# A change to a kernel

A Trainium2 kernel in raw Bass. Each change is traced through the code before it is run; then its result is given, and at the end why.

## The inputs

From the reference program:

~~~python
kernel_name = 'mk_dlrm_tower_d1_rec_r8_547c8e'
~~~

The reference program's inputs, by name, type and shape:

~~~text
r_bottom_output: float32 [512, 128]
ids: int32 [512, 26]
tbl_0: float32 [125000, 128]
tbl_1: float32 [1000, 128]
tbl_2: float32 [1000, 128]
tbl_3: float32 [12500, 128]
tbl_4: float32 [1000, 128]
tbl_5: float32 [12500, 128]
tbl_6: float32 [12500, 128]
tbl_7: float32 [12500, 128]
tbl_8: float32 [1250, 128]
tbl_9: float32 [12500, 128]
tbl_10: float32 [12500, 128]
tbl_11: float32 [12500, 128]
tbl_12: float32 [1250, 128]
tbl_13: float32 [1250, 128]
tbl_14: float32 [12500, 128]
tbl_15: float32 [1250, 128]
tbl_16: float32 [1000, 128]
tbl_17: float32 [1000, 128]
tbl_18: float32 [1000, 128]
tbl_19: float32 [1250, 128]
tbl_20: float32 [1000, 128]
tbl_21: float32 [1000, 128]
tbl_22: float32 [1250, 128]
tbl_23: float32 [1250, 128]
tbl_24: float32 [1000, 128]
tbl_25: float32 [1000, 128]
W_top1: float32 [479, 512]
b_top1: float32 [512]
W_top2: float32 [512, 256]
b_top2: float32 [256]
W_top3: float32 [256, 1]
~~~

## The kernel

This version passes the check below.

~~~python
from contextlib import ExitStack
import concourse.bass as bass
from concourse import mybir
F32 = mybir.dt.float32
F32R = mybir.dt.float32r
I32 = mybir.dt.int32
I16 = mybir.dt.int16
ALU = mybir.AluOpType
ACT = mybir.ActivationFunctionType
B = 512
D = 128
TABLES = 26
NF = TABLES + 1
LANES = 128
TILES = B // LANES
Q = 4
QP = 32
FP = 28
U = LANES // Q
LOOKED_UP = [1, 2, 4, 8, 16, 17, 18, 12, 20, 21, 24, 25]
LONG = [8, 12]
NL = len(LOOKED_UP)
GATHERED = [i for i in range(TABLES) if i not in LOOKED_UP]
NG = len(GATHERED)
SLOTS = [i + 1 for i in GATHERED + LOOKED_UP] + [0]
GROUP = 4
GROUPS = [range(a, min(a + GROUP, NG)) for a in range(0, NG, GROUP)]
TURNS = len(GROUPS)
FIRST_TILES = 3
KP = 125
KCS = (8, 10)
MAX_KC = max(KCS)
MAX_HALF = MAX_KC // 2
SPREAD = 112
DELTAS = NF // 2
ZG = 9
ZC = NF // ZG
ZK = ZG * DELTAS
H1, H2 = 512, 256
M1, M2 = H1 // 128, H2 // 128
UNIT = 16
UNITS = U // UNIT
BANKS = 2
GPS = 3
TOP = 3
LOOK = 4
WARM_UP = 3
WARM_ON = 2
OH_RING = 4
PARTS = 2
PART = B // PARTS
HL_RING = 2
LAST = TILES - 1
RAW_RING = 4
FIRST = 4
FAR_RING = 3
def group(t, g):
    slots = GROUPS[g]
    return range(slots[0], NG + 1) if g == TURNS - 1 and t >= FIRST_TILES else slots
def looked_up(j):
    return FIRST_TILES * LANES if j == 0 else B
def slot_of(j):
    return NG + j
def chunks(j):
    return KCS[1] if LOOKED_UP[j] in LONG else KCS[0]
def base_column(j):
    return 1 if LOOKED_UP[j] in LONG else 0
def work_order():
    order = []
    behind = {2: (0, 0), 3: (0, 1), 5: (0, 2), 6: (0, 3), 7: (1, 0), 8: (1, 1)}
    order += [("compare", 0, 0)]
    for j in range(NL - 2):
        order += [("compare", j + 1, 0), ("look", j, 0)]
        if j in behind:
            order.append(("turn", *behind[j]))
    order.append(("compare", NL - 1, 0))
    order += [("part", NL - 2, 0), ("part", NL - 2, 1), ("part", NL - 1, 0), ("part", NL - 1, 1), ("turn", 1, 2),
              ("bottom", 0, 0), ("turn", 1, 3), ("gram", 0), ("turn", 2, 0), ("part", NL - 2, 2), ("part", NL - 2, 3),
              ("part", NL - 1, 2), ("part", NL - 1, 3), ("pairs", 0), ("bottom", 0, 1), ("gram", 1), ("turn", 2, 1),
              ("l1", 0, 0), ("l1", 0, 1), ("turn", 2, 2), ("l1", 0, 2), ("l1", 0, 3), ("turn", 2, 3), ("pairs", 1),
              ("bottom", 1, 0), ("l2", 0), ("gram", 2), ("bottom", 1, 1), ("l1", 1, 0), ("l1", 1, 1), ("turn", 3, 0),
              ("l1", 1, 2), ("l1", 1, 3), ("pairs", 2), ("turn", 3, 1), ("l2", 1), ("bottom", 2, 0), ("bottom", 2, 1),
              ("l1", 2, 0), ("l1", 2, 1), ("turn", 3, 2), ("turn", 3, 3), ("bottom", 3, 0), ("gram", 3), ("l1", 2, 2),
              ("l1", 2, 3), ("l2", 2), ("pairs", 3), ("bottom", 3, 1), ("l1", 3, 0), ("l1", 3, 1), ("columns", 0),
              ("l1", 3, 2), ("l1", 3, 3), ("l2", 3, 0), ("l2", 3, 1), ("l3", 3)]
    order = [step if len(step) == 3 else (*step, 0) for step in order]
    return order
ORDER = work_order()
USES = [s for s in ORDER if s[0] in ("turn", "pairs", "l2", "columns", "l3")]
def bank(step, i, part=0):
    return USES.index((step, i, part)) % BANKS
def gram_bank(t, unit):
    return (UNITS * t + unit) % GPS
def top_bank(n):
    return GPS + (n + 1) % TOP
def look_bank(j):
    return (j - NL + 2) % LOOK
def spread_bank(j):
    return LOOK + j if j < 2 else look_bank(j)
def part_bank(j, samples):
    return look_bank(j) + 2 * samples
def paired(j):
    return j % 2 == 1
def by_act(j):
    return 0 < j < NL - 2 and (paired(j) or j >= FIRST)
def act_made(j):
    return sum(by_act(i) for i in range(j + 1))
def turn_count(t, g):
    return TURNS * t + g + 1
def tower(nc, bottom, ids, ids_t, ids_16, tables, w1, b1, w2, b2, b2_row, w3, w3_row, out):
    ctx = ExitStack()
    with ctx:
        def sb(name, shape, dt=F32):
            return ctx.enter_context(nc.sbuf_tensor(name, shape, dt))
        def sem(name):
            return ctx.enter_context(nc.semaphore(name))
        with (nc.sbuf_tensor("ids_b", [128, NL - FIRST, B], I16) as ids_b, nc.sbuf_tensor("far", [KP, FAR_RING, B], F32) as far,
              nc.sbuf_tensor("away", [KP, B], F32) as away, nc.sbuf_tensor("idt_h", [NL, B], I16) as idt_h,
              nc.sbuf_tensor("idt_i", [NL, B], I32) as idt_i, nc.sbuf_tensor("idt", [128, B], F32R) as idt,
              nc.sbuf_tensor("pick", [128, FIRST], F32R) as pick):
            pass
        gram = sb("gram", [128, 2, NF, U])
        pairs = sb("pairs", [128, NF - 1 + DELTAS, QP])
        zt = sb("zt", [ZK, 2, ZC, LANES])
        h1 = sb("h1", [128, 2, M1, LANES])
        h2 = sb("h2", [128, M2, LANES])
        biased = sb("biased", [128, H2])
        weighted = sb("weighted", [128, H2])
        z = sb("z", [128, NF * DELTAS])
        y = sb("y", [128, LAST])
        y_rows = sb("y_rows", [LAST, LANES])
        y_last = sb("y_last", [1, LANES])
        ids_sb = sb("ids_sb", [128, TILES * TABLES], I32)
        bot = sb("bot", [128, B])
        rows = sb("rows", [128, TILES, NG + 1, D])
        emb = sb("emb", [128, TILES, LANES, FP])
        raw = sb("raw", [KP, RAW_RING, MAX_KC * D])
        hi = sb("hi", [KP, HL_RING, MAX_KC * D], F32R)
        lo = sb("lo", [KP, HL_RING, MAX_KC * D], F32R)
        onehot = sb("onehot", [KP, OH_RING, MAX_HALF, B], F32R)
        row_i = sb("row_i", [KP, len(KCS)], I32)
        scrap = sb("scrap", [KP, 1])
        neg_row = sb("neg_row", [KP, len(KCS)])
        ident = sb("ident", [128, 128])
        w1z = sb("w1z", [ZK, ZC, H1])
        w1b = sb("w1b", [128, H1])
        w2_sb = sb("w2_sb", [128, M1, H2])
        w3_sb = sb("w3_sb", [128, M2])
        b1_sb = sb("b1_sb", [128, M1])
        b2_sb = sb("b2_sb", [128, M2])
        w3_rows = sb("w3_rows", [128, H2])
        b2_rows = sb("b2_rows", [128, H2])
        ring = ctx.enter_context(nc.psum_tensor("ring", [128, BANKS, 512], F32))
        acc = ctx.enter_context(nc.psum_tensor("acc", [128, GPS + TOP, 512], F32))
        ids_in = sem("ids_in")
        bot_in = sem("bot_in")
        w1z_in = sem("w1z_in")
        w2_in = sem("w2_in")
        w1b_in = sem("w1b_in")
        first_raw_in = sem("first_raw_in")
        raw_in = [sem(f"raw_in{k}") for k in range(RAW_RING)]
        rows_in = [[sem(f"rows_in{t}_{g}") for g in range(TURNS)] for t in range(TILES)]
        out_done = sem("out_done")
        ident_set = sem("ident_set")
        ones_set = sem("ones_set")
        row_set = sem("row_set")
        row_ready = sem("row_ready")
        hi_ready = sem("hi_ready")
        lo_ready = sem("lo_ready")
        idb_in = [sem(f"idb_in{k}") for k in range((NL - FIRST) // 2)]
        idt_in = sem("idt_in")
        idt_zero = sem("idt_zero")
        idt_ready = sem("idt_ready")
        idt_stored = sem("idt_stored")
        pick_ready = sem("pick_ready")
        first_ready = sem("first_ready")
        ids_spread = sem("ids_spread")
        far_ready = sem("far_ready")
        away_ready = sem("away_ready")
        oh_dve = sem("oh_dve")
        oh_first = sem("oh_first")
        oh_act = sem("oh_act")
        oh_late = sem("oh_late")
        oh_used = sem("oh_used")
        part_done = sem("part_done")
        emb_part = sem("emb_part")
        turned = sem("turned")
        emb_look = sem("emb_look")
        emb_bot = sem("emb_bot")
        emb_turned = sem("emb_turned")
        gram_done = sem("gram_done")
        cut_act = sem("cut_act")
        cut_dve = sem("cut_dve")
        pairs_ready = sem("pairs_ready")
        z_ready = sem("z_ready")
        pairs_done = sem("pairs_done")
        zt_ready = sem("zt_ready")
        l1_done = sem("l1_done")
        h1_ready = sem("h1_ready")
        l2_done = sem("l2_done")
        h2_act = sem("h2_act")
        h2_dve = sem("h2_dve")
        h2_biased = sem("h2_biased")
        y_ready = sem("y_ready")
        y_turned = sem("y_turned")
        y_copied = sem("y_copied")
        l3_done = sem("l3_done")
        y_last_ready = sem("y_last_ready")
        block = ctx.enter_context(nc.Block())
        @block.sync
        def _(sp):
            def load_rows(j, c0, c1, landed):
                table = tables[LOOKED_UP[j]].rearrange("(p k) d -> p (k d)", k=chunks(j))
                for p0, p1 in ((0, SPREAD), (SPREAD, KP)):
                    sp.dma_start(raw[p0:p1, j % RAW_RING, c0 * D:c1 * D],
                                 table[p0:p1, c0 * D:c1 * D]).then_inc(landed, 16)
            def load_ids(k):
                sp.dma_start(ids_b[:, 2 * k:2 * k + 2, :].rearrange("p j b -> p (j b)"),
                             ids_16[FIRST + 2 * k:FIRST + 2 * k + 2, :].rearrange("j b -> (j b)").unsqueeze(0)
                             .broadcast_to([128, 2 * B])).then_inc(idb_in[k], 16)
            sp.dma_start(idt_i[:], ids_t).then_inc(idt_in, 16)
            load_rows(0, 0, chunks(0) // 2, first_raw_in)
            load_rows(0, chunks(0) // 2, chunks(0), raw_in[0])
            load_rows(1, 0, chunks(1), raw_in[1])
            load_rows(2, 0, chunks(2), raw_in[2])
            load_rows(3, 0, chunks(3), raw_in[3])
            sp.wait_ge(idt_stored, 16)
            load_ids(0)
            for j in range(RAW_RING, NL):
                sp.wait_ge(lo_ready, 2 * (j - RAW_RING + 1))
                load_rows(j, 0, chunks(j), raw_in[j % RAW_RING])
                if j % 2 and (j - 3) // 2 < len(idb_in):
                    load_ids((j - 3) // 2)
                if j == NL // 2 - 2:
                    sp.dma_start(bot[:], bottom).then_inc(bot_in, 16)
            sp.wait_ge(oh_used, 2 * (NL - 4))
            sp.dma_start(w1b[:], w1[ZC * ZK:, :]).then_inc(w1b_in, 16)
            sp.dma_start(b1_sb[:], b1).then_inc(w1z_in, 16)
            sp.dma_start(b2_sb[:], b2).then_inc(w2_in, 16)
            sp.dma_start(w3_sb[:], w3).then_inc(w2_in, 16)
            sp.dma_start(b2_rows[:], b2_row.broadcast_to([128, H2])).then_inc(w2_in, 16)
            sp.dma_start(w3_rows[:], w3_row.broadcast_to([128, H2])).then_inc(w2_in, 16)
            sp.dma_start(w1z[:, 0, :], w1[0:ZK, :]).then_inc(w1z_in, 16)
            sp.wait_ge(oh_used, 2 * (NL - 3))
            for c in range(1, ZC):
                sp.dma_start(w1z[:, c, :], w1[c * ZK:(c + 1) * ZK, :]).then_inc(w1z_in, 16)
            sp.wait_ge(oh_used, 2 * (NL - 3) + 1)
            sp.dma_start(w2_sb[:], w2.rearrange("(c k) n -> k c n", c=M1)).then_inc(w2_in, 16)
            sp.wait_ge(y_copied, 1)
            sp.dma_start(out[0:LAST * LANES, :].rearrange("(t p) o -> t (p o)", p=LANES), y_rows[:]).then_inc(out_done, 16)
            sp.wait_ge(y_last_ready, 1)
            sp.dma_start(out[LAST * LANES:, :].rearrange("b o -> o b"), y_last[:]).then_inc(out_done, 16)
            sp.wait_ge(out_done, 16 * 2)
        @block.gpsimd
        def _(pool):
            for a, n in enumerate(KCS):
                nc.gpsimd.iota(row_i[:, a:a + 1], pattern=[[1, 1]], base=0, channel_multiplier=n).then_inc(row_set, 1)
            pool.wait_ge(ones_set, 1)
            nc.gpsimd.affine_select(out=ident[:], in_=ident[:], compare_op=ALU.is_equal, fill=0.0, base=0,
                                    pattern=[[-1, 128]], channel_multiplier=1).then_inc(ident_set, 1)
            pool.wait_ge(ids_in, 16)
            for t in range(TILES):
                for g in range(TURNS):
                    for slot in group(t, g):
                        table = (GATHERED + LOOKED_UP)[slot]
                        col = t * TABLES + table
                        nc.gpsimd.indirect_dma_start(
                            out=rows[:, t, slot, :], out_offset=None, in_=tables[table],
                            in_offset=bass.IndirectOffsetOnAxis(ap=ids_sb[:, col:col + 1], axis=0),
                        ).then_inc(rows_in[t][g], 16)
        @block.scalar
        def _(act):
            def split(j, half=0):
                if j >= HL_RING:
                    act.wait_ge(oh_used, 2 * (j - HL_RING + 1))
                if j == 0:
                    each = chunks(0) // 2 * D
                    act.wait_ge(raw_in[0] if half else first_raw_in, 32)
                    part = slice(half * each, (half + 1) * each)
                    nc.scalar.copy(hi[:, 0, part], raw[:, 0, part]).then_inc(hi_ready, 1)
                    return
                act.wait_ge(raw_in[j % RAW_RING], 32 * (j // RAW_RING + 1))
                nc.scalar.copy(hi[:, j % HL_RING, 0:chunks(j) * D], raw[:, j % RAW_RING, 0:chunks(j) * D]
                               ).then_inc(hi_ready, 2)
            def difference(j):
                if j < FIRST:
                    act.wait_ge(ids_spread, j + 1)
                    of = acc[0:KP, spread_bank(j), 0:looked_up(j)]
                else:
                    act.wait_ge(idb_in[(j - FIRST) // 2], 16)
                    of = ids_b[0:KP, j - FIRST, :]
                if j >= FAR_RING:
                    act.wait_ge(oh_dve, 2 * (j - FAR_RING + 1))
                c = base_column(j)
                nc.scalar.activation(far[:, j % FAR_RING, 0:looked_up(j)], of, ACT.Identity,
                                     bias=neg_row[:, c:c + 1]).then_inc(far_ready, 1)
            act.dma_start(ids_sb[:], ids).then_inc(ids_in, 16)
            act.wait_ge(row_ready, 1)
            nc.scalar.activation(scrap[:], neg_row[:, 0:1], ACT.Abs)
            for step, t, part in ORDER:
                if step == "compare":
                    if t == 0:
                        difference(0)
                        act.wait_ge(idt_ready, 1)
                        act.dma_start(ids_16, idt_h[:]).then_inc(idt_stored, 16)
                        split(0, 0)
                        difference(1)
                        split(0, 1)
                    elif t < HL_RING:
                        split(t)
                    if by_act(t):
                        if act_made(t) > 1:
                            act.wait_ge(oh_act, act_made(t) - 1)
                        act.wait_ge(far_ready, t + 1)
                        nc.scalar.activation(away[:], far[:, t % FAR_RING, :], ACT.Abs).then_inc(away_ready, 1)
                        act.wait_ge(away_ready, act_made(t))
                        n = 2 * t
                        if n >= OH_RING:
                            act.wait_ge(oh_used, n - OH_RING + 1)
                        nc.scalar.activation(onehot[:, n % OH_RING, 0, :], away[:], ACT.Relu,
                                             bias=1.0, scale=-1.0).then_inc(oh_act, 1)
                    if 0 < t < NL - 1:
                        difference(t + 1)
                elif step == "look":
                    if t + HL_RING < NL:
                        split(t + HL_RING)
                    if paired(t):
                        first, b = slot_of(t - 1), look_bank(t - 1)
                        act.wait_ge(oh_used, 2 * (t + 1))
                        tiles = FIRST_TILES if t == 1 else TILES
                        nc.scalar.copy(emb[:, 0:tiles, :, first:first + 2],
                                       acc[:, b:b + 2, 0:tiles * LANES].rearrange("d j (t p) -> d t p j", t=tiles)
                                       ).then_inc(emb_look, 1 if t == 1 else 2)
                        if t == 1:
                            nc.scalar.copy(emb[:, tiles:, :, first + 1],
                                           acc[:, b + 1, tiles * LANES:].rearrange("d (t p) -> d t p", p=LANES)
                                           ).then_inc(emb_look, 1)
                    if t == NL // 2:
                        act.wait_ge(bot_in, 16)
                        nc.scalar.copy(emb[:, :, :, NF - 1].rearrange("d t (u q) -> d t q u", q=Q),
                                       bot[:].rearrange("d (t q u) -> d t q u", t=TILES, q=Q)).then_inc(emb_bot, 1)
                elif step == "part":
                    samples, half = divmod(part, 2)
                    if (t, part) == (NL - 2, 1):
                        act.wait_ge(part_done, 1)
                        nc.scalar.copy(emb[:, 0:TILES // PARTS, :, slot_of(t)],
                                       acc[:, part_bank(t, 0), 0:PART].rearrange("d (t p) -> d t p", p=LANES)
                                       ).then_inc(emb_part, 1)
                    if (t, half) == (NL - 1, 1):
                        if samples == 0:
                            act.wait_ge(part_done, 2)
                            for i in range(TILES // PARTS):
                                nc.scalar.copy(emb[:, i, :, slot_of(t)],
                                               acc[:, part_bank(t, 0), i * LANES:(i + 1) * LANES]).then_inc(emb_part, 1)
                            continue
                        first, b = slot_of(NL - 2), part_bank(NL - 2, samples)
                        act.wait_ge(part_done, samples + 2)
                        nc.scalar.copy(emb[:, samples * TILES // PARTS:(samples + 1) * TILES // PARTS, :, first:first + 2],
                                       acc[:, b:b + 2, 0:PART].rearrange("d j (t p) -> d t p j", p=LANES)
                                       ).then_inc(emb_part, 1)
                elif step == "turn":
                    act.wait_ge(turned, turn_count(t, part))
                    b = bank(step, t, part)
                    slots = group(t, part)
                    n = len(slots)
                    nc.scalar.copy(emb[:, t, :, slots[0]:slots[0] + n],
                                   ring[:, b, 0:n * LANES].rearrange("d (p f) -> d p f", f=n)
                                   ).then_inc(emb_turned, 1)
                elif step == "gram":
                    if t >= 2:
                        act.wait_ge(pairs_ready, 2 * (t - 1))
                    act.wait_ge(gram_done, t * UNITS + 1)
                    nc.scalar.copy(gram[:, t % 2, :, 0:UNIT].rearrange("p g u -> p u g"),
                                   acc[:, gram_bank(t, 0), 0:UNIT * NF].rearrange("p (u g) -> p u g", g=NF)
                                   ).then_inc(cut_act, 1)
                elif step == "pairs":
                    if t >= 2:
                        act.wait_ge(l1_done, 2 * (t - 1))
                    act.wait_ge(pairs_done, t + 1)
                    b = bank(step, t)
                    nc.scalar.copy(zt[:, t % 2, :, :], ring[0:ZK, b, 0:ZC * LANES].rearrange("k (c p) -> k c p", c=ZC)
                                   ).then_inc(zt_ready, 1)
                elif step == "l1":
                    if t == 0:
                        act.wait_ge(w1z_in, 16 * (ZC + 1))
                    if t >= 2:
                        act.wait_ge(l2_done, t - 1)
                    half, m = divmod(part, M1 // 2)
                    if m == 0:
                        continue
                    act.wait_ge(l1_done, 2 * t + half + 1)
                    for n in range(M1 // 2):
                        m = M1 // 2 * half + n
                        nc.scalar.activation(h1[:, t % 2, m, :], acc[:, top_bank(2 * t + half), n * LANES:(n + 1) * LANES],
                                             ACT.Relu, bias=b1_sb[:, m:m + 1]).then_inc(h1_ready, 1)
                elif step == "l2" and (t, part) == (LAST, 0):
                    b = bank(step, t, part)
                    act.wait_ge(w2_in, 16 * 5)
                    act.wait_ge(l2_done, LAST + 1)
                    nc.scalar.activation(h2[:, 0, :], ring[:, b, 0:LANES], ACT.Relu,
                                         bias=b2_sb[:, 0:1]).then_inc(h2_act, 1)
                elif step == "columns":
                    act.wait_ge(y_turned, 1)
                    nc.scalar.copy(y_rows[:], ring[0:LAST, bank(step, t), 0:LANES]).then_inc(y_copied, 1)
                elif step == "l3":
                    act.wait_ge(l3_done, 1)
                    nc.scalar.copy(y_last[:], ring[0:1, bank(step, t), 0:LANES]).then_inc(y_last_ready, 1)
        @block.vector
        def _(dve):
            nc.vector.memset(ident[:], 1.0).then_inc(ones_set, 1)
            nc.vector.memset(idt[:].bitcast(F32), 0.0).then_inc(idt_zero, 1)
            dve.wait_ge(row_set, len(KCS))
            nc.vector.tensor_scalar(neg_row[:], row_i[:], -1.0, None, ALU.mult).then_inc(row_ready, 1)
            dve.wait_ge(ident_set, 1)
            nc.vector.tensor_copy(pick[:], ident[:, 0:FIRST]).then_inc(pick_ready, 1)
            dve.wait_ge(idt_in, 16)
            dve.wait_ge(idt_zero, 1)
            nc.vector.tensor_copy(idt[0:NL, :], idt_i[:]).then_inc(first_ready, 1)
            nc.vector.tensor_copy(idt_h[:], idt_i[:]).then_inc(idt_ready, 1)
            def rest(t, half):
                start, end = half * chunks(t) // 2 * D, (half + 1) * chunks(t) // 2 * D
                dve.wait_ge(hi_ready, 2 * t + half + 1)
                if t >= HL_RING:
                    dve.wait_ge(oh_used, 2 * (t - HL_RING + 1))
                nc.vector.tensor_tensor(lo[:, t % HL_RING, start:end], raw[:, t % RAW_RING, start:end],
                                        hi[:, t % HL_RING, start:end].bitcast(F32),
                                        ALU.subtract).then_inc(lo_ready, 1)
            for step, t, part in ORDER:
                if step == "compare":
                    dve.wait_ge(far_ready, t + 1)
                    for half in range(2):
                        n = 2 * t + half
                        if n >= OH_RING:
                            dve.wait_ge(oh_used, n - OH_RING + 1)
                        for k in range(1 if by_act(t) and half == 0 else 0, chunks(t) // 2):
                            c = half * chunks(t) // 2 + k
                            of = slice(0, looked_up(t) if t < NL - 2 else PART)
                            ins = nc.vector.tensor_scalar(onehot[:, n % OH_RING, k, of], far[:, t % FAR_RING, of], float(c),
                                                          None, ALU.is_equal)
                            if n == 0 and k < chunks(t) // 2 - 1:
                                ins.then_inc(oh_first, 1)
                        ins.then_inc(oh_dve, 1)
                        rest(t, half)
                    if t == NL - 1:
                        for n in range(2 * (NL - 2), 2 * NL):
                            j, half = divmod(n, 2)
                            for k in range(chunks(j) // 2):
                                c = half * chunks(j) // 2 + k
                                ins = nc.vector.tensor_scalar(onehot[:, n % OH_RING, k, PART:], far[:, j % FAR_RING, PART:],
                                                              float(c), None, ALU.is_equal)
                            ins.then_inc(oh_late, 1)
                elif step == "gram":
                    if t >= 2:
                        dve.wait_ge(pairs_ready, 2 * (t - 1))
                    dve.wait_ge(gram_done, t * UNITS + 2)
                    nc.vector.tensor_copy(gram[:, t % 2, :, UNIT:2 * UNIT].rearrange("p g u -> p u g"),
                                          acc[:, gram_bank(t, 1), 0:UNIT * NF].rearrange("p (u g) -> p u g", g=NF)
                                          ).then_inc(cut_dve, 1)
                    dve.wait_ge(cut_dve, t + 1)
                    dve.wait_ge(cut_act, t + 1)
                    if t:
                        dve.wait_ge(z_ready, t)
                    nc.vector.transpose(pairs[:, 0:NF - 1, :], gram[:, t % 2, 1:NF, :]).then_inc(pairs_ready, 1)
                    nc.vector.transpose(pairs[:, NF - 1:, :], gram[:, t % 2, 0:DELTAS, :]).then_inc(pairs_ready, 1)
                    dve.wait_ge(pairs_ready, 2 * (t + 1))
                    if t:
                        dve.wait_ge(pairs_done, t)
                    start = pairs[:, 0, 0:1]
                    picked = bass.AP(start.tensor, start.offset, [list(start.ap[0]), [QP + 1, NF], [QP, DELTAS]])
                    nc.vector.tensor_copy(z[:].rearrange("p (g e) -> p g e", g=NF), picked).then_inc(z_ready, 1)
                elif step == "l2" and t < LAST:
                    if t == 0:
                        dve.wait_ge(w2_in, 16 * 5)
                    if t:
                        dve.wait_ge(y_ready, t)
                    dve.wait_ge(l2_done, t + 1)
                    nc.vector.tensor_tensor(biased[:], ring[:, bank(step, t), 0:H2], b2_rows[:],
                                            ALU.add).then_inc(h2_biased, 1)
                    dve.wait_ge(h2_biased, t + 1)
                    nc.vector.scalar_tensor_tensor(weighted[:], biased[:], 0.0, w3_rows[:], ALU.max, ALU.mult,
                                                   accum_out=y[:, t:t + 1]).then_inc(y_ready, 1)
                elif step == "l2" and part == 1:
                    dve.wait_ge(l2_done, LAST + 2)
                    nc.vector.tensor_scalar(h2[:, 1, :], ring[:, bank(step, t, 1), 0:LANES],
                                            b2_sb[:, 1:2], 0.0, ALU.add, ALU.max).then_inc(h2_dve, 1)
        @block.tensor
        def _(pe):
            def wait_emptied(step, t, part=0):
                n = USES.index((step, t, part))
                if n < BANKS:
                    return
                was, i, g = USES[n - BANKS]
                if was == "turn":
                    pe.wait_ge(emb_turned, turn_count(i, g))
                elif was == "pairs":
                    pe.wait_ge(zt_ready, i + 1)
                elif was == "l2" and i < LAST:
                    pe.wait_ge(h2_biased, i + 1)
                elif was == "l2":
                    pe.wait_ge(h2_dve if g else h2_act, 1)
                elif was == "columns":
                    pe.wait_ge(y_copied, 1)
            def warm(count):
                for n in range(count):
                    nc.tensor.matmul(acc[:, look_bank(0), 0:LANES], ident[:], ident[:], start=True, stop=True)
            pe.wait_ge(ident_set, 1)
            warm(WARM_UP)
            for step, t, part in ORDER:
                b = bank(step, t, part) if step in ("turn", "pairs", "l2", "columns", "l3") else None
                if step == "compare":
                    if t > 0:
                        continue
                    pe.wait_ge(pick_ready, 1)
                    pe.wait_ge(first_ready, 1)
                    for n in range(FIRST):
                        nc.tensor.matmul(acc[:, spread_bank(n), 0:looked_up(n)], pick[:, n:n + 1].broadcast_to([128, 128]),
                                         idt[:, 0:looked_up(n)], start=True, stop=True).then_inc(ids_spread, 1)
                    warm(WARM_ON)
                elif step == "look":
                    if t >= LOOK:
                        pe.wait_ge(emb_look, (t - LOOK) // 2 * 2 + 2)
                    for half in range(2):
                        n = 2 * t + half
                        if n > 0:
                            pe.wait_ge(oh_dve, n + 1)
                        pe.wait_ge(hi_ready, n + 1)
                        for part_of in (hi, lo):
                            if part_of is lo:
                                pe.wait_ge(lo_ready, n + 1)
                            each = chunks(t) // 2
                            for i in range(each):
                                if n == 0 and part_of is hi:
                                    if i < each - 1:
                                        pe.wait_ge(oh_first, i + 1)
                                    else:
                                        pe.wait_ge(oh_dve, 1)
                                k = (i + 1) % each if half == 0 and by_act(t) else i
                                c = each * half + k
                                if part_of is hi and c == 0 and by_act(t):
                                    pe.wait_ge(oh_act, act_made(t))
                                mm = nc.tensor.matmul(acc[:, look_bank(t), 0:looked_up(t)], part_of[:, t % HL_RING, c * D:(c + 1) * D],
                                                      onehot[:, n % OH_RING, k, 0:looked_up(t)],
                                                      start=(half == 0 and i == 0 and part_of is hi),
                                                      stop=(half == 1 and i == each - 1 and part_of is lo))
                        mm.then_inc(oh_used, 1)
                elif step == "part":
                    samples, half = divmod(part, 2)
                    b = part_bank(t, samples)
                    if half == 0:
                        pe.wait_ge(emb_look, NL - 4 + 2 * samples)
                    n = 2 * t + half
                    if samples == 0:
                        pe.wait_ge(oh_dve, n + 1)
                        pe.wait_ge(hi_ready, n + 1)
                    else:
                        pe.wait_ge(oh_late, n - 2 * (NL - 2) + 1)
                    each = chunks(t) // 2
                    for part_of in (hi, lo):
                        if samples == 0 and part_of is lo:
                            pe.wait_ge(lo_ready, n + 1)
                        for i in range(each):
                            k = (i + 1) % each if half == 0 and by_act(t) else i
                            c = each * half + k
                            if samples == 0 and part_of is hi and c == 0 and by_act(t):
                                pe.wait_ge(oh_act, act_made(t))
                            mm = nc.tensor.matmul(acc[:, b, 0:PART], part_of[:, t % HL_RING, c * D:(c + 1) * D],
                                                  onehot[:, n % OH_RING, k, samples * PART:(samples + 1) * PART],
                                                  start=(half == 0 and i == 0 and part_of is hi),
                                                  stop=(half == 1 and i == each - 1 and part_of is lo))
                    if (t, half) == (NL - 1, 1) or (t, part) == (NL - 2, 1):
                        mm.then_inc(part_done, 1)
                elif step == "turn":
                    wait_emptied(step, t, part)
                    slots = group(t, part)
                    pe.wait_ge(rows_in[t][part], 16 * len(slots))
                    turn = ring[:, b, 0:len(slots) * LANES].rearrange("d (p f) -> d p f", f=len(slots))
                    for n, slot in enumerate(slots):
                        mm = nc.tensor.transpose(turn[:, :, n], rows[:, t, slot, :],
                                                 ident[:])
                    mm.then_inc(turned, 1)
                elif step == "gram":
                    if t == 0:
                        pe.wait_ge(emb_bot, 1)
                    pe.wait_ge(emb_part, t + 2 if t < TILES // PARTS else 4)
                    pe.wait_ge(emb_turned, turn_count(t, TURNS - 1))
                    for k in range(U):
                        unit, at = divmod(k, UNIT)
                        n = UNITS * t + unit
                        if n == 1 and at == 0:
                            pe.wait_ge(emb_part, 3)
                        if n == GPS - 1 and at == 0:
                            pe.wait_ge(emb_part, 4)
                        if n >= GPS and at == 0:
                            i, half = divmod(n - GPS, UNITS)
                            pe.wait_ge(cut_dve if half else cut_act, i + 1)
                        for q in range(Q):
                            one = emb[:, t, Q * k + q, 0:NF]
                            mm = nc.tensor.matmul(acc[QP * q:QP * q + NF, gram_bank(t, unit), at * NF:(at + 1) * NF],
                                                  one, one, start=True, stop=True)
                        if at == UNIT - 1:
                            mm.then_inc(gram_done, 1)
                elif step == "pairs":
                    wait_emptied(step, t)
                    pe.wait_ge(z_ready, t + 1)
                    for c in range(ZC):
                        mm = nc.tensor.transpose(ring[0:ZK, b, c * LANES:(c + 1) * LANES],
                                                 z[:, c * ZK:(c + 1) * ZK], ident[:])
                    mm.then_inc(pairs_done, 1)
                elif step == "bottom":
                    n = 2 * t + part
                    if n == 0:
                        pe.wait_ge(w1b_in, 16)
                    if n == 2:
                        pe.wait_ge(emb_part, 4)
                    if n >= TOP:
                        pe.wait_ge(h1_ready, M1 // 2 * (n - TOP + 1))
                    for m in range(M1 // 2):
                        c = M1 // 2 * part + m
                        nc.tensor.matmul(acc[:, top_bank(n), m * LANES:(m + 1) * LANES], w1b[:, c * 128:(c + 1) * 128],
                                         bot[:, t * LANES:(t + 1) * LANES], start=(m == 0), stop=False)
                elif step == "l1":
                    half, m = divmod(part, M1 // 2)
                    if part == 0:
                        pe.wait_ge(zt_ready, t + 1)
                    if t == 0 and part == 0:
                        pe.wait_ge(w1z_in, 16 * (ZC + 1))
                    for c in range(ZC):
                        mm = nc.tensor.matmul(acc[:, top_bank(2 * t + half), m * LANES:(m + 1) * LANES],
                                              w1z[:, c, part * 128:(part + 1) * 128], zt[:, t % 2, c, :],
                                              start=False, stop=(m == M1 // 2 - 1 and c == ZC - 1))
                    if part % 2:
                        mm.then_inc(l1_done, 1)
                elif step == "l2" and t < LAST:
                    wait_emptied(step, t)
                    if t == 0:
                        pe.wait_ge(w2_in, 16 * 5)
                    for k in range(M1):
                        pe.wait_ge(h1_ready, M1 * t + k + 1)
                        mm = nc.tensor.matmul(ring[:, b, 0:H2], h1[:, t % 2, k, :], w2_sb[:, k, :], start=(k == 0),
                                              stop=(k == M1 - 1))
                    mm.then_inc(l2_done, 1)
                elif step == "l2":
                    if part == 0:
                        wait_emptied(step, t, 0)
                        wait_emptied(step, t, 1)
                        turns = [(0, 0), (1, 0), (0, 1), (1, 1), (2, 0), (3, 0)]
                    else:
                        turns = [(2, 1), (3, 1)]
                    for k, m in turns:
                        if m == 0:
                            pe.wait_ge(h1_ready, M1 * t + k + 1)
                        mm = nc.tensor.matmul(ring[:, bank(step, t, m), 0:LANES], w2_sb[:, k, m * 128:(m + 1) * 128],
                                              h1[:, t % 2, k, :], start=(k == 0), stop=(k == M1 - 1))
                    mm.then_inc(l2_done, 1)
                elif step == "columns":
                    wait_emptied(step, t)
                    pe.wait_ge(y_ready, LAST)
                    nc.tensor.transpose(ring[0:LAST, b, 0:LANES], y[:], ident[:]).then_inc(y_turned, 1)
                elif step == "l3":
                    wait_emptied(step, t)
                    for k in range(M2):
                        pe.wait_ge(h2_dve if k else h2_act, 1)
                        mm = nc.tensor.matmul(ring[0:1, b, 0:LANES], w3_sb[:, k:k + 1], h2[:, k, :],
                                              start=(k == 0), stop=(k == M2 - 1))
                    mm.then_inc(l3_done, 1)
def pair_rows():
    rows = []
    for g in range(NF):
        for delta in range(1, DELTAS + 1):
            i, j = sorted((SLOTS[g], SLOTS[(g + delta) % NF]))
            rows.append(i * (2 * NF - i - 1) // 2 + j - i - 1)
    return rows
def kernel(**inputs):
    import numpy as np
    import concourse.bacc as bacc
    from concourse.bass_utils import run_bass_kernel_spmd
    nc = bacc.Bacc("TRN2", target_bir_lowering=False, num_devices=1)
    arrays = {}
    def given(name, array):
        array = np.ascontiguousarray(array)
        arrays[name] = array
        return nc.dram_tensor(name, array.shape, mybir.dt.from_np(array.dtype), kind="ExternalInput").ap()
    w1 = np.asarray(inputs["W_top1"])
    order = pair_rows() + list(range(NF * DELTAS, w1.shape[0]))
    ids = np.asarray(inputs["ids"]).reshape(TILES, Q, U, TABLES).transpose(0, 2, 1, 3).reshape(TILES, LANES, TABLES)
    bottom_d = given("bottom_t", np.asarray(inputs["r_bottom_output"]).T)
    ids_d = given("ids", ids.transpose(1, 0, 2).reshape(LANES, TILES * TABLES))
    ids_t_d = given("ids_t", ids.reshape(B, TABLES).T[LOOKED_UP])
    ids_16_d = nc.dram_tensor("ids_16", (NL, B), I16, kind="Internal").ap()
    tables_d = [given(f"tbl_{i}", inputs[f"tbl_{i}"]) for i in range(TABLES)]
    w1_d = given("w1", w1[order])
    b1_d = given("b1", np.asarray(inputs["b_top1"]).reshape(M1, 128).T)
    w2_d = given("w2", inputs["W_top2"])
    b2_d = given("b2", np.asarray(inputs["b_top2"]).reshape(M2, 128).T)
    b2_row_d = given("b2_row", np.asarray(inputs["b_top2"]).reshape(1, H2))
    w3_row_d = given("w3_row", np.asarray(inputs["W_top3"]).reshape(1, H2))
    w3_d = given("w3", np.asarray(inputs["W_top3"]).reshape(M2, 128).T)
    out_d = nc.dram_tensor("out", (B, 1), F32, kind="ExternalOutput").ap()
    tower(nc, bottom_d, ids_d, ids_t_d, ids_16_d, tables_d, w1_d, b1_d, w2_d, b2_d, b2_row_d, w3_d, w3_row_d, out_d)
    return run_bass_kernel_spmd(nc, [arrays], core_ids=[0]).results[0]["out"]
~~~

## The check

Each version is built for the chip and then run in the instruction-level simulator with its race detector on. The run must end, and the outputs must be finite and agree with the reference within bounds. A version can fail by a data race, a semaphore race, a deadlock, NaN or inf, wrong values, a read of memory that it has not written, or a refusal by the build. The simulator fills memory that was never written with NaN and refuses most reads of bytes that still belong to an earlier tile.

## Change 1, to the kernel above

~~~diff
--- before.py
+++ after.py
@@ -41,8 +41,8 @@
 UNIT = 16
 UNITS = U // UNIT
 BANKS = 2
-GPS = 3
-TOP = 3
+GPS = 2
+TOP = 4
 LOOK = 4
 WARM_UP = 3
 WARM_ON = 2
@@ -89,10 +89,8 @@
 USES = [s for s in ORDER if s[0] in ("turn", "pairs", "l2", "columns", "l3")]
 def bank(step, i, part=0):
     return USES.index((step, i, part)) % BANKS
-def gram_bank(t, unit):
-    return (UNITS * t + unit) % GPS
 def top_bank(n):
-    return GPS + (n + 1) % TOP
+    return GPS + (n + 2) % TOP
 def look_bank(j):
     return (j - NL + 2) % LOOK
 def spread_bank(j):
@@ -119,14 +117,12 @@
               nc.sbuf_tensor("idt_i", [NL, B], I32) as idt_i, nc.sbuf_tensor("idt", [128, B], F32R) as idt,
               nc.sbuf_tensor("pick", [128, FIRST], F32R) as pick):
             pass
-        gram = sb("gram", [128, 2, NF, U])
         pairs = sb("pairs", [128, NF - 1 + DELTAS, QP])
         zt = sb("zt", [ZK, 2, ZC, LANES])
         h1 = sb("h1", [128, 2, M1, LANES])
         h2 = sb("h2", [128, M2, LANES])
         biased = sb("biased", [128, H2])
         weighted = sb("weighted", [128, H2])
-        z = sb("z", [128, NF * DELTAS])
         y = sb("y", [128, LAST])
         y_rows = sb("y_rows", [LAST, LANES])
         y_last = sb("y_last", [1, LANES])
@@ -189,10 +185,7 @@
         emb_bot = sem("emb_bot")
         emb_turned = sem("emb_turned")
         gram_done = sem("gram_done")
-        cut_act = sem("cut_act")
-        cut_dve = sem("cut_dve")
         pairs_ready = sem("pairs_ready")
-        z_ready = sem("z_ready")
         pairs_done = sem("pairs_done")
         zt_ready = sem("zt_ready")
         l1_done = sem("l1_done")
@@ -366,13 +359,6 @@
                     nc.scalar.copy(emb[:, t, :, slots[0]:slots[0] + n],
                                    ring[:, b, 0:n * LANES].rearrange("d (p f) -> d p f", f=n)
                                    ).then_inc(emb_turned, 1)
-                elif step == "gram":
-                    if t >= 2:
-                        act.wait_ge(pairs_ready, 2 * (t - 1))
-                    act.wait_ge(gram_done, t * UNITS + 1)
-                    nc.scalar.copy(gram[:, t % 2, :, 0:UNIT].rearrange("p g u -> p u g"),
-                                   acc[:, gram_bank(t, 0), 0:UNIT * NF].rearrange("p (u g) -> p u g", g=NF)
-                                   ).then_inc(cut_act, 1)
                 elif step == "pairs":
                     if t >= 2:
                         act.wait_ge(l1_done, 2 * (t - 1))
@@ -450,24 +436,14 @@
                                                               float(c), None, ALU.is_equal)
                             ins.then_inc(oh_late, 1)
                 elif step == "gram":
-                    if t >= 2:
-                        dve.wait_ge(pairs_ready, 2 * (t - 1))
-                    dve.wait_ge(gram_done, t * UNITS + 2)
-                    nc.vector.tensor_copy(gram[:, t % 2, :, UNIT:2 * UNIT].rearrange("p g u -> p u g"),
-                                          acc[:, gram_bank(t, 1), 0:UNIT * NF].rearrange("p (u g) -> p u g", g=NF)
-                                          ).then_inc(cut_dve, 1)
-                    dve.wait_ge(cut_dve, t + 1)
-                    dve.wait_ge(cut_act, t + 1)
-                    if t:
-                        dve.wait_ge(z_ready, t)
-                    nc.vector.transpose(pairs[:, 0:NF - 1, :], gram[:, t % 2, 1:NF, :]).then_inc(pairs_ready, 1)
-                    nc.vector.transpose(pairs[:, NF - 1:, :], gram[:, t % 2, 0:DELTAS, :]).then_inc(pairs_ready, 1)
-                    dve.wait_ge(pairs_ready, 2 * (t + 1))
                     if t:
                         dve.wait_ge(pairs_done, t)
-                    start = pairs[:, 0, 0:1]
-                    picked = bass.AP(start.tensor, start.offset, [list(start.ap[0]), [QP + 1, NF], [QP, DELTAS]])
-                    nc.vector.tensor_copy(z[:].rearrange("p (g e) -> p g e", g=NF), picked).then_inc(z_ready, 1)
+                    dve.wait_ge(gram_done, UNITS * (t + 1))
+                    grams = acc[:, 0:UNITS, 0:UNIT * NF].rearrange("p n (u g) -> p g n u", g=NF)
+                    nc.vector.transpose(pairs[:, 0:NF - 1, :].rearrange("p g (n u) -> p g n u", n=UNITS),
+                                        grams[:, 1:NF]).then_inc(pairs_ready, 1)
+                    nc.vector.transpose(pairs[:, NF - 1:, :].rearrange("p g (n u) -> p g n u", n=UNITS),
+                                        grams[:, 0:DELTAS]).then_inc(pairs_ready, 1)
                 elif step == "l2" and t < LAST:
                     if t == 0:
                         dve.wait_ge(w2_in, 16 * 5)
@@ -585,26 +561,23 @@
                     pe.wait_ge(emb_turned, turn_count(t, TURNS - 1))
                     for k in range(U):
                         unit, at = divmod(k, UNIT)
-                        n = UNITS * t + unit
-                        if n == 1 and at == 0:
+                        if t == 0 and k == UNIT:
                             pe.wait_ge(emb_part, 3)
-                        if n == GPS - 1 and at == 0:
-                            pe.wait_ge(emb_part, 4)
-                        if n >= GPS and at == 0:
-                            i, half = divmod(n - GPS, UNITS)
-                            pe.wait_ge(cut_dve if half else cut_act, i + 1)
+                        if t and k == 0:
+                            pe.wait_ge(pairs_ready, 2 * t)
                         for q in range(Q):
                             one = emb[:, t, Q * k + q, 0:NF]
-                            mm = nc.tensor.matmul(acc[QP * q:QP * q + NF, gram_bank(t, unit), at * NF:(at + 1) * NF],
+                            mm = nc.tensor.matmul(acc[QP * q:QP * q + NF, unit, at * NF:(at + 1) * NF],
                                                   one, one, start=True, stop=True)
                         if at == UNIT - 1:
                             mm.then_inc(gram_done, 1)
                 elif step == "pairs":
                     wait_emptied(step, t)
-                    pe.wait_ge(z_ready, t + 1)
+                    pe.wait_ge(pairs_ready, 2 * (t + 1))
                     for c in range(ZC):
-                        mm = nc.tensor.transpose(ring[0:ZK, b, c * LANES:(c + 1) * LANES],
-                                                 z[:, c * ZK:(c + 1) * ZK], ident[:])
+                        start = pairs[:, ZG * c, ZG * c:ZG * c + 1]
+                        picked = bass.AP(start.tensor, start.offset, [list(start.ap[0]), [QP + 1, ZG], [QP, DELTAS]])
+                        mm = nc.tensor.transpose(ring[0:ZK, b, c * LANES:(c + 1) * LANES], picked, ident[:])
                     mm.then_inc(pairs_done, 1)
                 elif step == "bottom":
                     n = 2 * t + part
~~~

### Trace

1. Diff, hunk by hunk.
- `GPS = 2`, `TOP = 4`: `acc` stays at 6 banks, with gram banks 0-1 and top banks 2-5.
- `gram_bank` goes and `top_bank(n)` becomes `2 + (n + 2) % 4`.
- SBUF tensors `gram` and `z` are removed, so every later allocation moves.
- Semaphores `cut_act`, `cut_dve`, `z_ready` are removed.
- The ACT "gram" copy is removed.
- DVE "gram": two transposes read PSUM banks 0-1 directly into `pairs`; the copy into `z` is gone.
- PE "gram": bank is `unit`, with waits on `emb_part` 3 and `pairs_ready` 2t.
- PE "pairs": it transposes from a strided view of `pairs` after `pairs_ready` 2(t+1).

2. Top banks. n=0..7 gives 4, 5, 2, 3, 4, 5, 2, 3. Is each emptied before reuse? n=4 waits `h1_ready` >= 2, n=5 waits 4, n=6 waits 6, n=7 waits 8. Each is the count after ACT has read half n-4. Banks 2 and 3 at n=2, 3 held `part_bank(10,1)`=2 and `part_bank(11,1)`=3. Their reader raises `emb_part` to 4, and `if n == 2: pe.wait_ge(emb_part, 4)` covers both. In `bottom`, `start=(m == 0)` clears the bank's bits, m=1 overwrites, and l1 accumulates. No gram start touches banks 2-5.

3. Gram banks. At t=0, bank 0 holds part (10,0), released by `emb_part` 1, and the wait is 2. Bank 1 holds part (11,0), read by two copies that bring the count to 3; `if t == 0 and k == UNIT: pe.wait_ge(emb_part, 3)` covers it. For t=1..3, `pairs_ready` >= 2t means both transposes of t-1 have finished. Data: tile 1 needs count 3 (`t + 2`), tiles 2-3 need 4. Closed.

4. Removed waits around `pairs`. DVE overwrites `pairs` for t only after `pairs_done` t, when PE's reads of t-1 are complete. PE reads after both transposes of t. DVE waits `gram_done` 2(t+1), so both banks are complete. In ORDER, gram 1 follows pairs 0, gram 2 follows pairs 1, and gram 3 follows pairs 2, so no cycle appears.

5. Transpose operands. The input view is p, then g step 1, n step 512 (count 2), u step 27 (count 16): three free dims plus partition, fitting a 4-D pattern. In each transpose, each g yields 32 elements, one 32x32 block per quadrant, written to one row of `pairs`. VectorE may read PSUM, and there is one PSUM input. Rows 27-31 of each quadrant hold old look/part results: banks 0-1 were written over 512 columns by looks such as j=2 and j=3, so they are finite, and the pick never uses columns from them (u comes from free, g from partition, g < 27).

6. Pick. The start is 9c*33 with steps [33, 9] and [32, 13], so element (g, e) is `pairs[g+e][g]`. The last one is row 38, column 26, inside 39x32. This matches the former `z` order. The count is 117 = ZK. Whether the builder takes a three-dimensional input for `nc.tensor.transpose` is not shown.

7. SBUF layout. The opening `with (...): pass` allocates seven temporaries and frees them at once, and later tensors are laid over the same bytes. Sizes per partition: `ids_b` 8*512*2=8192, `far` 6144, `away` 2048, `idt_h` 1024, `idt_i` 2048, `idt` 2048, `pick` 16. From the common base:
- `ids_b` 0-8192
- `far` 8192-14336
- `away` 14336-16384
- `idt_h` 16384-17408
- `idt_i` 17408-19456
- `idt` 19456-21504
- `pick` to 21520

8. What lay over them before? `gram` 2*27*32*4=6912, `pairs` 39*32*4=4992 to 11904, `zt` 3072 to 14976, `h1` 4096 to 19072, `h2` to 20096, `biased` to 21120, `weighted` to 22144. All are written late. Then `z` 1404, `y` 12, `y_rows` 512 and `y_last` 512 brought `ids_sb` to about 24.6 KB, past 21520.

9. After the change: `pairs` 0-4992, `zt` to 8064, `h1` to 12160, `h2` to 13184, `biased` to 14208, `weighted` to 15232, `y` to 15244, `y_rows` to 15756, `y_last` to 16268, `ids_sb` (416 B) to 16684, `bot` (2048) to 18732, `rows` (30720) from 18732. Alignment of `y` may add some 20 bytes. So `ids_sb` covers the tail of `away` and the first 300 bytes of `idt_h`, `bot` covers `idt_h` and `idt_i`, and the start of `rows` covers `idt_i`, `idt` and `pick`.

10. Are those accesses ordered by accident? `ids_sb` is filled at once by `act.dma_start(ids_sb[:], ids).then_inc(ids_in, 16)`. DVE writes `idt_h` on partitions 0-11 by `nc.vector.tensor_copy(idt_h[:], idt_i[:])`, after waits on `row_set`, `ident_set`, `idt_in` and `idt_zero`. None of them follows `ids_in`; only Pool waits on `ids_in`, after its increments of `row_set` and `ident_set`. Two writers of the same bytes are unordered.

11. `rows` too. Pool's first gathers write `rows[:, 0, 0, :]` at 18732-19244, over `idt_i`, and slots 1-5 over `idt` and `pick`. They wait only on `ids_in` and `ones_set`. DVE reads `idt_i` and writes `idt` and `pick`, and PE reads `idt` and `pick` in the spread matmuls. Nothing makes Pool wait for `first_ready` or `ids_spread`, so this is a second race.

12. `away` overlaps `ids_sb` by about 100 bytes. ACT writes `away` from the first `by_act` compare (t=1) while Pool's DMAs still read `ids_sb`. Indices could be corrupted, giving wrong rows or out-of-range gathers.

13. `bot` is loaded at j == 4, after `lo_ready` >= 2, which comes after the early use of `idt_h` and `idt_i` on DVE; SP also waits `idt_stored`. That overlap is ordered.

14. Weighing. The PSUM and semaphore rewrite holds. Removing 8316 bytes from the overlay pulls `ids_sb` and `rows` onto live start-up temporaries, and the unordered accesses exist on every schedule. The race at start-up would be met before bad indices or wrong values. A build refusal of the new transpose operands is possible but has no line behind it. The forecast is a data race.

Verdict before the run: it fails with a data race (chance of passing: 5 in 100).

### Result

The version was refused by the build.

~~~text
AssertionError: matmul: the stationary operand (lhsT) lowers to [[1248, 128], [33, 9], [32, 13]], which must be a [K, M] pattern with exactly one free dimension (got 3 dims including the partition dim); slice or rearrange lhsT so its free dims merge (the compiler back end: "RHS AP can only have one free dimension")
  line 672, in kernel: tower(nc, bottom_d, ids_d, ids_t_d, ids_16_d, tables_d, w1_d, b1_d, w2_d, b2_d, b2_row_d, w3_d, w3_row_d, out_d)
  line 462, in tower: @block.tensor
  line 580, in _: mm = nc.tensor.transpose(ring[0:ZK, b, c * LANES:(c + 1) * LANES], picked, ident[:])
~~~

## Trying a fix

The message is about the stationary operand of `nc.tensor.transpose`. `picked` in the PE "pairs" step lowers to [[1248, 128], [33, 9], [32, 13]]: 1248 is the row of `pairs`, 39 * 32 elements, over 128 partitions; [33, 9] is `[QP + 1, ZG]` and [32, 13] is `[QP, DELTAS]`. Nine steps of 33 and thirteen of 32 do not merge, and only one free dimension is allowed. The change set this off by replacing the contiguous slice of `z` with that view. The repair supplies a contiguous copy, so `z`, its DVE copy and `z_ready` return, while both transposes still read PSUM. The deletions of `gram` and `z` together caused the overlap of steps 9 to 12: `ids_sb` and `rows` slid onto live start-up temporaries. Placing `w1z`, which is loaded late, before `ids_sb` moves them clear.

~~~diff
--- before.py
+++ after.py
@@ -124,7 +124,9 @@
         biased = sb("biased", [128, H2])
         weighted = sb("weighted", [128, H2])
+        z = sb("z", [128, NF * DELTAS])
         y = sb("y", [128, LAST])
         y_rows = sb("y_rows", [LAST, LANES])
         y_last = sb("y_last", [1, LANES])
+        w1z = sb("w1z", [ZK, ZC, H1])
         ids_sb = sb("ids_sb", [128, TILES * TABLES], I32)
         bot = sb("bot", [128, B])
@@ -139,5 +141,4 @@
         neg_row = sb("neg_row", [KP, len(KCS)])
         ident = sb("ident", [128, 128])
-        w1z = sb("w1z", [ZK, ZC, H1])
         w1b = sb("w1b", [128, H1])
         w2_sb = sb("w2_sb", [128, M1, H2])
@@ -187,4 +188,5 @@
         gram_done = sem("gram_done")
         pairs_ready = sem("pairs_ready")
+        z_ready = sem("z_ready")
         pairs_done = sem("pairs_done")
         zt_ready = sem("zt_ready")
@@ -438,5 +440,5 @@
                 elif step == "gram":
                     if t:
-                        dve.wait_ge(pairs_done, t)
+                        dve.wait_ge(z_ready, t)
                     dve.wait_ge(gram_done, UNITS * (t + 1))
                     grams = acc[:, 0:UNITS, 0:UNIT * NF].rearrange("p n (u g) -> p g n u", g=NF)
@@ -445,4 +447,10 @@
                     nc.vector.transpose(pairs[:, NF - 1:, :].rearrange("p g (n u) -> p g n u", n=UNITS),
                                         grams[:, 0:DELTAS]).then_inc(pairs_ready, 1)
+                    dve.wait_ge(pairs_ready, 2 * (t + 1))
+                    if t:
+                        dve.wait_ge(pairs_done, t)
+                    start = pairs[:, 0, 0:1]
+                    picked = bass.AP(start.tensor, start.offset, [list(start.ap[0]), [QP + 1, NF], [QP, DELTAS]])
+                    nc.vector.tensor_copy(z[:].rearrange("p (g e) -> p g e", g=NF), picked).then_inc(z_ready, 1)
                 elif step == "l2" and t < LAST:
                     if t == 0:
@@ -574,9 +582,8 @@
                 elif step == "pairs":
                     wait_emptied(step, t)
-                    pe.wait_ge(pairs_ready, 2 * (t + 1))
+                    pe.wait_ge(z_ready, t + 1)
                     for c in range(ZC):
-                        start = pairs[:, ZG * c, ZG * c:ZG * c + 1]
-                        picked = bass.AP(start.tensor, start.offset, [list(start.ap[0]), [QP + 1, ZG], [QP, DELTAS]])
-                        mm = nc.tensor.transpose(ring[0:ZK, b, c * LANES:(c + 1) * LANES], picked, ident[:])
+                        mm = nc.tensor.transpose(ring[0:ZK, b, c * LANES:(c + 1) * LANES],
+                                                 z[:, c * ZK:(c + 1) * ZK], ident[:])
                     mm.then_inc(pairs_done, 1)
                 elif step == "bottom":
~~~

Each slice of `z` has one free dimension. DVE rewrites `pairs` after `z_ready` and `z` after `pairs_done`. By the byte counts `w1z` covers about 17672 to 23816, past `away` at 16384 and beyond `pick` at 21520, and its loads follow `oh_used`, so `ids_sb` and `rows` lie clear. The total stays below the original by the size of `gram`. The risks are the PSUM-reading transposes, which have not yet run, and an overlay order missed in the count. Chance of passing: 80 in 100.

The patched version passed the check.

The run confirms that `z[:, c * ZK:(c + 1) * ZK]` is accepted, that the two transposes from PSUM build, and that the patched version is free of races and right in value in the simulator; it was not run on a chip. The patch cures the fault for the check. It gives up the pick straight from `pairs`, with its VectorE copy back. Moving `w1z` was never tested alone, so its need is unproven. No other place needs mending.

## Why change 1 failed

The deciding rule comes from the message: lhsT must be a [K, M] pattern with exactly one free dimension. The Trainium skill's TensorE page gives the transpose as a matmul of the data with an identity, `out = in.T @ identity`, so the data is the stationary operand. Two free dims that both have a count above one merge only where the outer step is the inner count times the inner step. Before the change, a VectorE copy packed the pick into `z`.

On a chip. The build refuses this version, so no program exists and nothing reaches a chip.

The trace in hindsight. Step 6 reached the right line. It worked out both steps of the view, then ended at "Whether the builder takes a three-dimensional input for `nc.tensor.transpose` is not shown." Step 14 ranked a refusal below the race because it "has no line behind it". Neither step asked which matmul operand `picked` becomes, nor whether 33 equals 13 × 32, which is 416. Operands in the kernel before the change pointed the way: `z[:, c * ZK:(c + 1) * ZK]`, `rows[:, t, slot, :]` and `one` each have one free dim. A refusal by the build also comes before any race can be run.

The byte sums of steps 7 to 9 recount correctly. If the tensors are laid out in order, as those steps take them to be, `ids_sb` at 16268 and `rows` at 18732 overlap the start-up temporaries. That second fault is likely, but no run showed it. In the patched version `z` and `w1z` put `ids_sb` at about 23816, past 21520. With `z` alone it would have started at about 17672, still inside `idt_i`.

To carry over. When a view with several free dims is the data of a TensorE transpose or the lhsT of a matmul without DoubleRow, check that its free dims merge into one: for dims of count above one and nonzero step, each outer step must equal the next inner count times the inner step.
